# A change to a kernel

A Trainium2 kernel in Tile. Each change is traced through the code before it is run; then its result is given, and at the end why.

## The inputs

The reference program's inputs, by name, type and shape:

~~~text
L0_attn_src: float32 [4, 1024, 128]
L0_attn_ln1_g: float32 [128]
L0_attn_ln1_b: float32 [128]
L0_attn_ln2_g: float32 [128]
L0_attn_ln2_b: float32 [128]
L0_attn_W1: float32 [128, 512]
L0_attn_b1: float32 [512]
L0_attn_W2: float32 [512, 128]
L0_attn_b2: float32 [128]
L0_ffn_gate_w: float32 [8, 128]
L0_ffn_w1: float32 [8, 512, 128]
L0_ffn_b1: float32 [8, 512]
L0_ffn_w2: float32 [8, 128, 512]
L0_ffn_b2: float32 [8, 128]
L0_ffn_sw1: float32 [512, 128]
L0_ffn_sb1: float32 [512]
L0_ffn_sw2: float32 [128, 512]
L0_ffn_sb2: float32 [128]
L0_c: float32 [4, 128]
L0_wmod: float32 [128, 768]
~~~

## The kernel

This version passes the check below. Parts that the changes do not touch are left out, as marked.

~~~python
from contextlib import ExitStack
import concourse.bass as bass
import concourse.tile as tile
from concourse import mybir
from concourse._compat import with_exitstack
from concourse.masks import make_identity
F32 = mybir.dt.float32
BF16 = mybir.dt.bfloat16
I32 = mybir.dt.int32
AF = mybir.ActivationFunctionType
ALU = mybir.AluOpType
AX = mybir.AxisListType
P = 128
D = 128
B, S = 4, 1024
H, DH = 16, 8
W = 32
QT_N = 64
F = 512
NF = F // P
E = 8
BT = 4
GR = 256
SOON = 5
NSOON = (2 * 512 * SOON - E * (GR - 1)) // GR
REST = 2 * 4096 - NSOON * GR
NBIG = (REST // P - E) // 2
NSMALL = REST // P + E - 1 - 2 * NBIG
NLATE = NBIG + NSMALL
NG = NSOON + NLATE
LIST = 4096 + GR
ROWS = E * LIST + E * GR
WROW = F + NF * D + NF
TPB = S // P
NT = B * TPB
NBLK = NT // BT
LATE = NBLK - 3
EPS = 1e-5
MASKED = -1e9
# ... lines 40 to 58 left out
):
    nc = tc.nc
    cp = ctx.enter_context(tc.tile_pool(name="const", bufs=1))
    def const(name, shape, dtype=F32):
        return cp.tile(shape, dtype, tag=name, name=name)
    one = ctx.enter_context(tc.tile_pool(name="one", bufs=1))
    two = ctx.enter_context(tc.tile_pool(name="two", bufs=2))
    small = ctx.enter_context(tc.tile_pool(name="small", bufs=3))
# ... lines 67 to 69 left out
    def load_x(b, half):
        t0 = b * TPB + half * BT
        nc.sync.dma_start(xr[:, t0 : t0 + BT, :], x_v[b][:, half * BT : (half + 1) * BT, :])
    load_x(0, 0)
    ct = two.tile([P, B], F32, tag="yg", name="ct", bufs=3)
    nc.sync.dma_start(ct, c_t)
    wm = two.tile([P, 6 * D], F32, tag="ex", name="wm", bufs=3)
# ... lines 77 to 83 left out
    psb = ctx.enter_context(tc.tile_pool(name="psb", bufs=3, space=bass.MemoryType.PSUM))
    pss = ctx.enter_context(tc.tile_pool(name="pss", bufs=1, space=bass.MemoryType.PSUM))
    shared_bank = ctx.enter_context(tc.tile_pool(name="psq", bufs=1, space=bass.MemoryType.PSUM)).tile(
        [P, 512], F32, tag="shared", name="shared_bank"
    )
    engines = mybir.EngineType
    ctx.enter_context(
        tc.manual_schedule(
            engines={engines.PE, engines.DVE, engines.Activation, engines.Pool, engines.SP}
        )
    )
    def bank(name, shape=None):
        return pss.tile(shape or [P, 512], F32, tag="bank", name=name)
    def bcast(v, n=BT):
        return v.unsqueeze(1).to_broadcast([P, n, D])
    ones_p = const("ones_p", [P, P], BF16)
    tri_p = const("tri_p", [P, P], BF16)
    nc.vector.memset(ones_p, 1.0)
    def warm(n):
        for k in range(n):
            nc.tensor.matmul(
                shared_bank, lhsT=ones_p, rhs=ones_p.unsqueeze(1).to_broadcast([P, BT, P]),
                start=True, stop=True,
            )
    warm(14)
    ident = const("ident", [P, P])
    make_identity(nc, ident)
    sc = const("sc", [P, B])
    nc.scalar.activation(sc, ct, AF.Silu)
    scb = one.tile([P, BT * P], F32, tag="x1t", name="scb").rearrange("p (b q) -> p b q", q=P)
    nc.vector.tensor_copy(scb, sc.unsqueeze(2).to_broadcast([P, B, P]))
    nhalf = const("nhalf", [P, BT])
    nc.gpsimd.memset(nhalf, -0.5)
    identb = const("identb", [P, P], BF16)
    nc.vector.tensor_copy(identb, ident)
    blk = const("blk", [P, 4])
    nc.vector.tensor_reduce(
        blk, ident.rearrange("p (g j d) -> p j g d", j=4, d=DH), AX.XY, ALU.max
    )
    SUB, PARTS, SPAN = 16, 3, 3 * W
    RQ = SUB + PARTS
    near = const("near", [P, 3, SPAN], BF16)
    far = const("far", [P, 8, P], BF16)
    def mask_rows(rows, first):
        for sign in (1, -1):
            nc.gpsimd.affine_select(
                out=rows, in_=rows, pattern=[[sign * first, rows.shape[1]], [-sign, rows.shape[2]]],
                compare_op=ALU.is_ge, fill=MASKED, base=W, channel_multiplier=sign,
            )
    def make_near():
        nc.gpsimd.memset(near[0:32, :, :], 0.0)
        mask_rows(near[0:32, :, :], 32)
    def make_far():
        nc.gpsimd.memset(far[0:32, :, :], 1.0)
        nc.gpsimd.memset(far[0:SUB, :, :], 0.0)
        mask_rows(far[0:SUB, :, :], SUB)
    def to_groups(rows):
        for g in range(1, 4):
            nc.sync.dma_start(rows[32 * g : 32 * (g + 1), :, :], rows[0:32, :, :])
    DV = DH + 1
    v9s = [const(f"v9{i}", [P, TPB, H // 2, 3, DV]) for i in range(2)]
    def of_heads(v9, t):
        return v9[:, t, :, 0:3:2, 0:DH]
# ... lines 147 to 149 left out
    hot = two.tile([P, SUB], F32, tag="yg", name="hot", bufs=3)
    nc.vector.tensor_reduce(hot, ident.rearrange("p (b r) -> p r b", r=SUB), AX.X, ALU.max)
    h2t = const("h2t", [P, NT * P])
    SETS = 8
    lists = tc.dram_tile([ROWS, D + 2], F32, name="lists")
# ... lines 155 to 157 left out
    blanks = [
        two.tile([P, SETS, D + 2], F32, tag="wg", name=f"blank{k}", bufs=4) for k in range(3)
    ]
    def whole(rows):
        return rows.bitcast(I32)
    def make_blank(k):
        nc.gpsimd.memset(blanks[k], 0.0)
    def make_lists():
# ... lines 166 to 170 left out
        nc.gpsimd.iota(
            list_of, pattern=[[LIST, E]], base=0, channel_multiplier=0,
            allow_small_or_imprecise_dtypes=True,
        )
        nc.gpsimd.iota(
            place_of, pattern=[[2 * BT * P, NBLK], [1, BT]], base=0, channel_multiplier=2 * BT,
            allow_small_or_imprecise_dtypes=True,
        )
    def clear_lists(e):
# ... lines 180 to 184 left out
        r0 = min(e, E) * LIST + max(e - E, 0) * SETS * P
        end = r0 + (LIST if e < E else SETS * P)
        while r0 < end:
            n = min(SETS, (end - r0) // P)
            nc.sync.dma_start(
                lists[r0 : r0 + n * P, :].rearrange("(p n) c -> p n c", n=n), blank[:, 0:n, :]
            )
            r0 += n * P
    make_near()
    to_groups(near)
    make_far()
    g1 = const("g1", [P, D])
    nc.sync.dma_start(g1, ln1_g.partition_broadcast(P))
    b1f = const("b1f", [P, D])
    nc.sync.dma_start(b1f, ln1_b.partition_broadcast(P))
    fb2 = two.tile([P, D], F32, tag="xt", name="fb2")
    nc.sync.dma_start(fb2, ffb2.partition_broadcast(P))
    gb2 = two.tile([P, 2, D], F32, tag="yg", name="gb2", bufs=3)
    nc.sync.dma_start(gb2[:, 0, :], ln2_g.partition_broadcast(P))
    nc.sync.dma_start(gb2[:, 1, :], ln2_b.partition_broadcast(P))
    f1 = const("f1", [P, F])
    nc.sync.dma_start(f1, ffw1)
    f2 = const("f2", [P, NF, D])
    nc.sync.dma_start(f2, ffw2.rearrange("(c p) d -> p c d", p=P))
    fb1 = const("fb1", [P, NF])
    nc.sync.dma_start(fb1, ffb1)
    gate = const("gate", [P, E])
    nc.sync.dma_start(gate, gate_t)
    for b in range(1, B):
        load_x(b, 0)
        load_x(b, 1)
    b2e = const("b2e", [E + 1, D])
    nc.sync.dma_start(b2e, b2)
    ws = const("ws", [P, WROW])
    nc.sync.dma_start(ws, wcat[E * P : (E + 1) * P, :])
    to_groups(far)
    stats = {}
    BY_SCALAR = "b"
    def measure(src, tag):
        st = small.tile([P, BT, 6], F32, tag="st", name=f"st_{tag}")
        mv = small.tile([P, BT, 2], F32, tag="mv", name=f"mv_{tag}")
        rs = small.tile([P, BT], F32, tag="rs", name=f"rs_{tag}")
        for t in range(BT):
            nc.vector.bn_stats(st[:, t, :], src[:, t, :])
        for t in range(BT):
            nc.vector.bn_aggr(mv[:, t, :], st[:, t, :])
        nc.gpsimd.tensor_scalar(rs, mv[:, :, 1], EPS, None, ALU.add)
        nc.gpsimd.tensor_tensor(rs, rs, nhalf, ALU.pow)
        nm = None
        if tag[0] in BY_SCALAR:
            nm = small.tile([P, BT], F32, tag="nmean", name=f"nm_{tag}")
            nc.gpsimd.tensor_scalar(nm, mv[:, :, 0], -1.0, None, ALU.mult)
            nc.gpsimd.tensor_tensor(nm, nm, rs, ALU.mult)
        stats[tag] = mv, rs, nm
    def apply(dst, src, tag):
        mv, rs, nm = stats.pop(tag)
        for t in range(BT):
            if nm is not None:
                nc.scalar.activation(
                    dst[:, t, :], src[:, t, :], AF.Identity,
                    bias=nm[:, t : t + 1], scale=rs[:, t : t + 1],
                )
                continue
            nc.vector.tensor_scalar(
                dst[:, t, :], src[:, t, :], mv[:, t, 0:1], rs[:, t : t + 1], ALU.subtract, ALU.mult
            )
    def wide_bank(name):
        return psb.tile([P, 2, 512], F32, tag="big", name=name)[:, 0, :]
    def turned(dst, src, scale, shift, name, space=bank):
        pt = space(name)
        for t in range(BT):
            nc.tensor.transpose(pt[:, t * P : (t + 1) * P], src[:, t, :], ident)
        nc.scalar.activation(dst, pt, AF.Identity, bias=shift, scale=scale)
    modt = const("modt", [P, 4, B])
    mod = const("mod", [P, B, 3, D])
    early = one.tile([P, NF * BT * P], F32, tag="hf", name="early")
    early = early.rearrange("p (s b a d) -> p s b a d", s=2, b=B, d=D)
    raw, signs = early[:, 0, :, :, :], early[:, 1, :, :, :]
    def modulation_columns():
        pm = bank("pmt")
        for k, a in enumerate((0, 1, 3, 4)):
            nc.tensor.matmul(
                pm[:, k * B : (k + 1) * B], lhsT=wm[:, a * D : (a + 1) * D], rhs=sc,
                start=True, stop=True,
            )
        pm = pm[:, 0 : 4 * B].rearrange("p (k b) -> p k b", b=B)
        nc.vector.tensor_copy(modt, pm)
        for k in (1, 3):
            nc.vector.tensor_scalar(modt[:, k, :], modt[:, k, :], 1.0, None, ALU.add)
    def modulation_rows():
        pm = psb.tile([P, B, 2, D], F32, tag="big", name="pmr")
        for b in range(B):
            for k, a in enumerate((2, 5)):
                nc.tensor.matmul(
                    pm[:, b, k, :], lhsT=scb[:, b, :], rhs=wm[:, a * D : (a + 1) * D],
                    start=True, stop=True, skip_group_check=True,
                )
        return pm
    def modulation_raw(pm):
        nc.scalar.activation(raw, pm, AF.Copy, scale=4.0)
    def modulation_signs():
        nc.vector.tensor_scalar(signs, raw, 0.0, 0.5, ALU.is_ge, ALU.subtract)
    def modulation_sizes():
        nc.vector.tensor_tensor(raw, raw, signs, ALU.mult)
    def modulation_gates():
        for k, dst in ((1, mod[:, :, 2, :]), (0, raw[:, :, 0, :])):
            nc.vector.scalar_tensor_tensor(
                dst, raw[:, :, k, :], 0.5, signs[:, :, k, :], ALU.max, ALU.mult
            )
    def modulation_maps():
        for k in range(2):
            g = gb2[:, k, :].unsqueeze(1).to_broadcast([P, B, D])
            nc.vector.tensor_tensor(mod[:, :, k, :], raw[:, :, 0, :], g, ALU.mult)
    heads = {}
    normed = {}
    def half_of(b, half):
        t0 = b * TPB + half * BT
        return xr[:, t0 : t0 + BT, :]
    def measure_x(b, half):
        measure(half_of(b, half), f"a{b}_{half}")
    def apply_x(b, half):
        if (b, half) == (0, 1):
            n4 = two.tile([P, BT, D], F32, tag="y", name="n4_0_1")
        else:
            n4 = one.tile([P, BT, D], F32, tag="n4", name=f"n4_{b}_{half}")
        apply(n4, half_of(b, half), f"a{b}_{half}")
        normed[b, half] = n4
    def keys(b, half):
        if half == 0:
            heads[b] = (
                two.tile([P, S], F32, tag="kt", name=f"kt{b}"),
                two.tile([P, 4, S], F32, tag="ks", name=f"ks{b}"),
                two.tile([P, 2 * TPB - 2, H // 2, 3, DV], F32, tag="win", name=f"win{b}"),
            )
        kt, ks, _ = heads[b]
        cols = slice(half * BT * P, (half + 1) * BT * P)
        turned(
            kt[:, cols], normed.pop((b, half)), modt[:, 1, b : b + 1], modt[:, 0, b : b + 1],
            f"pk{b}_{half}",
        )
    def spread_keys(b, half, j):
        kt, ks, _ = heads[b]
        cols = slice(half * BT * P, (half + 1) * BT * P)
        if j < 2:
            nc.vector.tensor_scalar(ks[:, j, cols], kt[:, cols], blk[:, j : j + 1], None, ALU.mult)
        else:
            nc.scalar.activation(ks[:, j, cols], kt[:, cols], AF.Copy, scale=blk[:, j : j + 1])
    def make_v(b, half):
        v9 = v9s[b % 2]
        kt = heads[b][0]
        pt = bank(f"pv{b}_{half}")
        for t in range(BT):
            cols = slice((half * BT + t) * P, (half * BT + t + 1) * P)
            nc.tensor.transpose(pt[:, t * P : (t + 1) * P], kt[:, cols], ident)
        pt = pt.rearrange("p (t h s d) -> p t h s d", h=H // 2, s=2, d=DH)
        for s in range(2):
            nc.scalar.copy(
                v9[:, half * BT : (half + 1) * BT, :, 2 * s, 0:DH], pt[:, :, :, s, :]
            )
        if half:
# ... lines 345 to 351 left out
    def window(t, qi):
        return min(max(t * P + qi * QT_N - W, 0), S - P)
    def offset(t, qi):
        return (t * P + qi * QT_N - window(t, qi)) // W
    nms, nqs, exps, pos = {}, {}, {}, {}
    def scores(i):
        b, t = divmod(i, TPB)
        kt, ks, _ = heads[b]
        ps = [psb.tile([P, 2, 512], F32, tag="big", name=f"s_{i}_{gp}") for gp in range(2)]
        heads_of = lambda g: ps[g // 2][:, g % 2, 0 : 4 * SPAN].rearrange("p (j k) -> p j k", k=SPAN)
        tiles = []
        for c in range(4):
            q0 = t * P + c * W
            k0 = min(max(q0 - W, 0), S - SPAN)
            for g in range(4):
                rows = slice(W * g, W * (g + 1))
                tiles.append((heads_of(g)[W * c : W * (c + 1), :, :], rows, q0, k0))
        for to, rows, q0, k0 in tiles:
            u = (q0 - k0) // W
            mark = nc.tensor.matmul(
                to, lhsT=identb[rows, rows],
                rhs=near[rows, u, :].unsqueeze(1).to_broadcast([W, 4, SPAN]),
                start=True, stop=False, skip_group_check=True,
            )
        small_done["s", i] = mark
        for to, rows, q0, k0 in tiles:
            nc.tensor.matmul(
                to, lhsT=kt[rows, q0 : q0 + W], rhs=ks[rows, :, k0 : k0 + SPAN],
                start=False, stop=True, skip_group_check=True,
            )
        scored[i] = ps
        spare[i] = ps[0][:, :, 4 * SPAN : 512]
    def peaks(i):
        nm = small.tile([P, H], F32, tag="nm", name=f"nm{i}")
        ps = scored.pop(i)
        for gp in range(2):
            nc.vector.tensor_reduce(
                nm[:, 8 * gp : 8 * gp + 8].rearrange("p (g j) -> p g j", g=2),
                ps[gp][:, :, 0 : 4 * SPAN].rearrange("p g (j k) -> p g j k", k=SPAN),
                AX.X, ALU.max, negate=True,
            )
        maxes[i] = nm
    small_done, scored, maxes, spare = {}, {}, {}, {}
    def parts_of(i):
        nm = maxes.pop(i)
        parts = npads[i % 2].rearrange("p j (g r) -> p r g j", r=32)[:, SUB:RQ, :, :]
        rest = small.tile([P, H], F32, tag="rest", name=f"rest{i}")
        by_group = lambda v: v.rearrange("p (g j) -> p g j", j=4)
        nc.gpsimd.tensor_copy(parts[:, 0, :, :], by_group(nm))
        nc.gpsimd.tensor_tensor(by_group(rest), by_group(nm), parts[:, 0, :, :], ALU.subtract)
        nc.gpsimd.tensor_copy(parts[:, 1, :, :], by_group(rest))
        nc.gpsimd.tensor_tensor(
            parts[:, 2, :, :], by_group(rest), parts[:, 1, :, :], ALU.subtract
        )
    def maxima(i):
        if i + 1 < NT:
            pq = spare.pop(i + 1)
        else:
            pq = psb.tile([P, 2, 512], F32, tag="big", name="pq")[:, :, 4 * SPAN : 512]
        pq = pq.bitcast(BF16)
        for j in range(4):
            half = slice(j % 2 * P, (j % 2 + 1) * P)
            nc.tensor.transpose(pq[:, j // 2, half], npads[i % 2][:, j, :], identb)
        nqs[i] = two.tile([P, 4, P], BF16, tag="nq", name=f"nq{i}")
        nc.scalar.copy(nqs[i].rearrange("p (a j) q -> p a (j q)", a=2), pq)
    def exponentials(i):
        b, t = divmod(i, TPB)
        kt, ks, _ = heads[b]
        nq = nqs.pop(i)
        ps = [psb.tile([P, 2, 4, 2, QT_N], F32, tag="big", name=f"st_{i}_{gp}") for gp in range(2)]
        both = offset(t, 0) == offset(t, 1)
        for qi in range(1 if both else 2):
            mine = slice(0, 2) if both else slice(qi, qi + 1)
            for k in range(QT_N // SUB):
                w, sub = 2 * offset(t, qi) + k, slice(SUB * k, SUB * (k + 1))
                for g in range(4):
                    rows = slice(32 * g, 32 * g + RQ)
                    mark = nc.tensor.matmul(
                        ps[g // 2][:, g % 2, :, mine, sub],
                        lhsT=far[rows, w, :],
                        rhs=nq.rearrange("p j (a q) -> p j a q", a=2)[rows, :, mine, sub],
                        start=k == 0 and qi == 0, stop=False, skip_group_check=True,
                    )
        small_done["e", i] = mark
        for qi in range(2):
            q0, k0 = t * P + qi * QT_N, window(t, qi)
            for g in range(4):
                rows = slice(32 * g, 32 * (g + 1))
                nc.tensor.matmul(
                    ps[g // 2][:, g % 2, :, qi, :],
                    lhsT=kt[rows, k0 : k0 + P], rhs=ks[rows, :, q0 : q0 + QT_N],
                    start=False, stop=True, skip_group_check=True,
                )
        exps[i] = ps
    def evaluate(i, gp):
        ex = two.tile([P, 2, 4, 2, QT_N], F32, tag="ex", name=f"ex_{i}_{gp}", bufs=3)
        nc.scalar.activation(ex, exps[i][gp], AF.Exp)
        exps[i, gp] = ex
    blocks = {}
    def values(i):
# ... lines 452 to 454 left out
        for r in range(2):
            for qi in range(2):
                w = 2 * t + qi
                edge = w == 0 or w == 2 * TPB - 1
                v = v9[:, t, :, :, :] if edge else win[:, w - 1, :, :, :]
                for s in (1, 0):
                    for c in range(4):
                        h = 8 * r + 2 * c + s
                        own = v[:, h // 2, s : 2 * s + 1, :].rearrange("p s d -> p (s d)")
                        gp, g2, j = h // 8, h // 4 % 2, h % 4
                        nc.tensor.matmul(
                            o[32 * c : 32 * c + DV * (s + 1), r, qi * QT_N : (qi + 1) * QT_N],
                            lhsT=own, rhs=exps[i, gp][:, g2, j, qi, :],
                            start=s == 1 and r == 0 and qi == 0, stop=s == 0, skip_group_check=True,
                        )
        pos[i] = one.tile([P, 2, P], F32, tag="ot", name=f"ot{i}")
        nc.scalar.copy(pos[i], o)
    def turn_values(i):
        b, t = divmod(i, TPB)
        o = shared_bank[:, 256:512]
        ot = pos.pop(i)
        for r in range(2):
            nc.tensor.transpose(o[:, r * P : (r + 1) * P], ot[:, r, :], ident)
        o = o.rearrange("p (c r) -> p c r", r=32)[:, :, 0 : 2 * DV]
        o = o.rearrange("p c (s d) -> p c s d", d=DV)
        if i % BT == 0:
            blocks[i // BT] = two.tile([P, BT, D], F32, tag="y", name=f"y{i // BT}")
        y = blocks[i // BT][:, i % BT, :].rearrange("p (h s d) -> p h s d", s=2, d=DH)
        rd = small.tile([P, H // 2, 2], F32, tag="rd", name=f"rd{i}")
# ... lines 484 to 489 left out
    def x_of(m):
        return xr[:, m * BT : (m + 1) * BT, :]
    def mod_of(m, k):
        return mod[:, m * BT // TPB, k, :]
    def measure_y(m):
        measure(blocks[m], f"b{m}")
    def apply_y(m):
        x1 = two.tile([P, BT, D], F32, tag="x1", name=f"x1_{m}")
        apply(x1, blocks.pop(m), f"b{m}")
        kept[m] = (x1,)
    def turn(m, space=bank):
        (x1,) = kept[m]
        x1t = one.tile([P, BT * P], F32, tag="x1t", name=f"x1t_{m}")
        turned(x1t, x1, g1t, b1t, f"px1_{m}", space)
        nc.gpsimd.tensor_tensor(x1, x1, bcast(g1), ALU.mult)
        nc.gpsimd.tensor_tensor(x1, x1, bcast(b1f), ALU.add)
        nc.gpsimd.tensor_tensor(x_of(m), x_of(m), bcast(mod_of(m, 1)), ALU.add)
        hf = one.tile([P, NF, BT * P], F32, tag="hf", name=f"hf_{m}")
        kept[m] = x1, x1t, hf
    def widen(m, c):
        x1, x1t, hf = kept[m]
        pf = bank(f"pf{m}_{c}")
        nc.tensor.matmul(pf, lhsT=f1[:, c * P : (c + 1) * P], rhs=x1t, start=True, stop=True)
        nc.scalar.activation(hf[:, c, :], pf, AF.Relu, bias=fb1[:, c : c + 1])
    def widen_pair(m, c0):
        _, x1t, hf = kept[m]
        pf = psb.tile([P, 2, BT * P], F32, tag="big", name=f"pf{m}_{c0}")
        for c in range(2):
            w = f1[:, (c0 + c) * P : (c0 + c + 1) * P]
            nc.tensor.matmul(pf[:, c, :], lhsT=w, rhs=x1t, start=True, stop=True)
        for c in range(2):
            bias = fb1[:, c0 + c : c0 + c + 1]
            nc.scalar.activation(hf[:, c0 + c, :], pf[:, c, :], AF.Relu, bias=bias)
    def narrow(m, space=bank):
        x1, _, hf = kept[m]
        pg = space(f"pg{m}").rearrange("p (t d) -> p t d", d=D)
        for t in range(BT):
            for c in range(NF):
                nc.tensor.matmul(
                    pg[:, t, :], lhsT=hf[:, c, t * P : (t + 1) * P], rhs=f2[:, c, :],
                    start=c == 0, stop=c == NF - 1,
                )
        kept[m] = x1, pg
    def add_ff(m):
        x1, pg = kept[m]
        nc.vector.tensor_tensor(x1, x1, pg, ALU.add)
    def measure_ff(m):
        measure(kept[m][0], f"c{m}")
    def apply_ff(m):
        x1, _ = kept[m]
        apply(x1, x1, f"c{m}")
        nc.gpsimd.tensor_tensor(x1, x1, bcast(mod_of(m, 0)), ALU.mult)
    def add_x(m):
        nc.vector.tensor_tensor(x_of(m), x_of(m), kept[m][0], ALU.add)
        measure(x_of(m), f"d{m}")
    def apply_x2(m):
        apply(kept[m][0], x_of(m), f"d{m}")
    def turn_again(m, space=bank):
        x1, _ = kept.pop(m)
        b = m * BT // TPB
        turned(
            h2t[:, m * BT * P : (m + 1) * BT * P], x1, modt[:, 3, b : b + 1], modt[:, 2, b : b + 1],
            f"ph{m}", space,
        )
    routing = {}
    def corner(name):
        return shared_bank
    def score_experts(m, space=bank):
        lg = space(f"pl{m}")[:, 0 : BT * E].rearrange("p (t e) -> p t e", e=E)
        for t in range(BT):
            cols = slice((m * BT + t) * P, (m * BT + t + 1) * P)
            nc.tensor.matmul(lg[:, t, :], lhsT=h2t[:, cols], rhs=gate, start=True, stop=True)
        routing[m] = lg
    def start_route(m):
        lg = routing[m]
        mx = small.tile([P, BT], F32, tag="mx", name=f"mx{m}")
        nc.vector.tensor_reduce(mx, lg, AX.X, ALU.max, negate=True)
        pr = small.tile([P, BT, E], F32, tag="pr", name=f"pr{m}")
        nc.vector.tensor_tensor(pr, lg, mx.unsqueeze(2).to_broadcast([P, BT, E]), ALU.add)
        routing[m] = pr
    def route_exp(m):
        nc.scalar.activation(routing[m], routing[m], AF.Exp)
    def route(m):
        pr = routing[m]
        sm = small.tile([P, BT], F32, tag="sm", name=f"sm{m}")
        nc.vector.tensor_reduce(sm, pr, AX.X, ALU.add)
        nc.vector.reciprocal(sm, sm)
        nc.vector.tensor_tensor(pr, pr, sm.unsqueeze(2).to_broadcast([P, BT, E]), ALU.mult)
        four = [P, BT, E, E]
        other, own = pr.unsqueeze(2).to_broadcast(four), pr.unsqueeze(3).to_broadcast(four)
        gt = small.tile(four, BF16, tag="gt", name=f"gt{m}", bufs=1)
        eq = small.tile(four, BF16, tag="eq", name=f"eq{m}", bufs=1)
        nc.vector.tensor_tensor(gt, other, own, ALU.is_gt)
        nc.vector.tensor_tensor(eq, other, own, ALU.is_equal)
        nc.vector.tensor_tensor(eq, eq, tri.unsqueeze(1).to_broadcast(four), ALU.mult)
        nc.vector.tensor_tensor(gt, gt, eq, ALU.add)
        rk = small.tile([P, BT, E], F32, tag="rk", name=f"rk{m}")
        nc.vector.tensor_reduce(rk, gt, AX.X, ALU.add)
        nc.vector.scalar_tensor_tensor(
            we[:, m * BT : (m + 1) * BT, 0:E], rk, 2.0, pr, ALU.is_lt, ALU.mult
        )
        mine = small.tile([P, BT, E], BF16, tag="mine", name=f"mine{m}", bufs=2)
        nc.vector.tensor_scalar(mine, rk, 2.0, None, ALU.is_lt)
        upto = small.tile([P, BT + 1, E], BF16, tag="upto", name=f"upto{m}", bufs=2)
        if m == 0:
            nc.vector.memset(upto[:, 0, :], 0.0)
        else:
            nc.vector.tensor_copy(upto[:, 0, :], counted[m - 1][:, BT, :])
        for t in range(BT):
            nc.vector.tensor_tensor(upto[:, t + 1, :], upto[:, t, :], mine[:, t, :], ALU.add)
        counted[m] = upto
        routing[m] = rk, pr, mine
    counted, listed, mapped = {}, {}, []
    def turn_back(m, space=bank):
        pt = space(f"pb{m}")
        for t in range(BT):
            cols = slice((m * BT + t) * P, (m * BT + t + 1) * P)
            nc.tensor.transpose(pt[:, t * P : (t + 1) * P], h2t[:, cols], ident)
        pt = pt.rearrange("p (t d) -> p t d", d=D)
        rows2 = [
            two.tile([P, BT, D + 2], F32, tag=f"row{k}", name=f"row{m}_{k}") for k in range(2)
        ]
        for k in range(2):
            nc.scalar.copy(rows2[k][:, :, 0:D], pt)
        listed[m] = rows2
    def count(m, space=bank):
        _, _, mine = routing[m]
        both = space(f"pc{m}")
        pc = both[:, 0 : BT * E]
        flat = lambda v: v.rearrange("p t e -> p (t e)")
        nc.tensor.matmul(pc, lhsT=tri_p, rhs=flat(mine), start=True, stop=False)
        nc.tensor.matmul(pc, lhsT=ones_p, rhs=flat(counted[m][:, 0:BT, :]), start=False, stop=True)
        if m in (SOON - 1, NBLK - 1):
            pn = both[:, BT * E : (BT + 1) * E]
            nc.tensor.matmul(pn, lhsT=ones_p, rhs=counted[m][:, BT, :], start=True, stop=True)
            mapped.append(pn)
        routing[m] = (*routing[m], pc.rearrange("p (t e) -> p t e", e=E))
    def locate(m):
        rk, pr, _, pc = routing[m]
        at_row = small.tile([P, BT, E], F32, tag="at_row", name=f"at_row{m}")
        nc.vector.tensor_tensor(
            at_row, pc, list_of.unsqueeze(1).to_broadcast([P, BT, E]), ALU.add
        )
        routing[m] = rk, pr, at_row
    def address(m):
        rk, pr, at_row = routing.pop(m)
        rowf = small.tile([P, 2, BT], F32, tag="rowf", name=f"rowf{m}")
        rowi = small.tile([P, 2, BT], I32, tag="rowi", name=f"rowi{m}")
        for k in range(2):
            row = listed[m][k]
            for v, dst in ((at_row, rowf[:, k, :]), (pr, row[:, :, D])):
                own = small.tile([P, BT, E], F32, tag="own", name=f"own{m}_{k}")
                nc.vector.scalar_tensor_tensor(own, rk, float(k), v, ALU.is_equal, ALU.mult)
                nc.vector.tensor_reduce(dst, own, AX.X, ALU.add)
            nc.vector.tensor_scalar(
                whole(row)[:, :, D + 1], place_of[:, m * BT : (m + 1) * BT], float(k * BT), None,
                ALU.add,
            )
        nc.vector.tensor_copy(rowi, rowf)
        listed[m] = listed[m], rowi
    sent = []
    def alone(inst, group, why):
        tc.declare_no_dep(inst, group=group, reason=why)
        tc.add_to_no_dep_group(group, inst)
    between = const("between", [P, 1])
    def apart():
        nc.gpsimd.memset(between, 0.0)
    def send_one(m, t, k, i=None, part=None):
        rows2, rowi = listed[m]
        apart()
        go_out = nc.gpsimd.indirect_dma_start(
            out=lists, out_offset=bass.IndirectOffsetOnAxis(ap=rowi[:, k, t : t + 1], axis=0),
            in_=rows2[k][:, t, :], in_offset=None,
        )
        alone(go_out.ins, "lists", "every row of the lists is written by one token")
        sent.append(go_out.ins)
        mark = small_done.get((part, i if part == "s" else i and i - 2))
        if mark is not None:
            tc.add_manual_dep(
                go_out.ins, mark.ins.name,
                mybir.DependencyInfo(mybir.DependencyClass.Sync, mybir.DependencyReason.DATA),
                reason="no scatter beside TensorE's small products",
            )
    def send(m, t):
        for k in range(2):
            if (t, k) in unsent.get(m, [(t, k)]):
                send_one(m, t, k)
    order, smalls = [(k, 2) for k in range(NSOON)], 0
    for k in range(NBIG):
        order.append((k, 2))
        while (smalls + 1) * NBIG <= (k + 1) * NSMALL:
            order.append((NBIG + smalls, 1))
            smalls += 1
    begins_soon = const("begins_soon", [P, 2, NSOON], I32)
    begins = const("begins", [P, 2, NLATE], I32)
    def start_map():
        big = two.tile([P, 2 * BT * P], F32, tag="ex", name="map", bufs=3)
# ... lines 687 to 692 left out
        ):
            nc.gpsimd.iota(
                v, pattern=[[by, v.shape[1]]], base=base, channel_multiplier=0,
                allow_small_or_imprecise_dtypes=True,
            )
        pn = mapped.pop()
        nc.vector.tensor_copy(big[:, 128 : 128 + E], pn)
        mapped.append((big, steps, names, number, ahead))
    def in_front(pairs, first, sums):
        nc.vector.tensor_tensor(sums, tri, pairs.unsqueeze(1).to_broadcast([P, E, E]), ALU.mult)
        nc.vector.tensor_reduce(first, sums, AX.X, ALU.add)
# ... lines 704 to 721 left out
    def soon_map():
        big, steps, names, number, ahead = mapped[0]
# ... lines 724 to 744 left out
        spread(
            big, own, whose, names[:, 0:E], [(slice(0, NSOON), origin)], ahead[:, 0:NSOON],
            begins_soon,
        )
        nc.vector.tensor_scalar(used, first, -1.0, float(NSOON), ALU.mult, ALU.add)
        nc.vector.scalar_tensor_tensor(used, used, 0.0, full, ALU.max, ALU.min)
        nc.vector.tensor_scalar(used, used, float(GR), None, ALU.mult)
        nc.vector.tensor_tensor(base, list_of, used, ALU.add)
    def rest():
        pn, big = mapped.pop(), mapped[0][0]
        nc.vector.tensor_tensor(big[:, 128 : 128 + E], pn, big[:, 312 : 312 + E], ALU.subtract)
    def make_map():
        ((big, steps, names, number, ahead),) = mapped
# ... lines 758 to 784 left out
        done = big[:, 456 : 456 + NLATE * E].rearrange("p (g e) -> p g e", e=E)
        kinds = slice(0, NBIG), slice(NBIG, NLATE)
        for k, own in enumerate(kinds):
            size = [P, own.stop - own.start, E]
            nc.vector.tensor_tensor(
                done[:, own, :], last[:, k, :].unsqueeze(1).to_broadcast(size),
                number[:, own].unsqueeze(2).to_broadcast(size), ALU.is_le,
            )
        whose = big[:, 200 : 200 + NLATE]
        nc.vector.tensor_reduce(whose, done, AX.X, ALU.add)
        origin = big[:, 232 : 232 + 2 * (E + 1)].rearrange("p (k e) -> p k e", k=2)
        for k, size in enumerate((GR, P)):
            nc.vector.scalar_tensor_tensor(
                origin[:, k, 0:E], first[:, k, :], float(-size), base, ALU.mult, ALU.add
            )
        nc.vector.scalar_tensor_tensor(
# ... lines 801 to 810 left out
    def after(get, others):
        for inst in others:
            tc.add_manual_dep(
                get.ins, inst.name,
                mybir.DependencyInfo(mybir.DependencyClass.Sync, mybir.DependencyReason.DATA),
                reason="the rows of the lists are there",
            )
    def fetch(g):
        k, n = order[g]
        table = begins_soon if g < NSOON else begins
        row = nc.sync.value_load(table[0:1, 0, k : k + 1], min_val=0, max_val=ROWS - n * P)
        whose = nc.sync.value_load(table[0:1, 1, k : k + 1], min_val=0, max_val=(E - 1) * P)
        def weights_of():
            wg = two.tile([P, WROW], F32, tag="wg", name=f"wg{g}", bufs=4)
            return wg, nc.sync.dma_start(wg, wcat[bass.ds(whose, P), :])
# ... lines 826 to 828 left out
        xg = two.tile([P, 2, D + 2], F32, tag="xg", name=f"xg{g}", bufs=6)[:, 0:n, :]
        get = nc.sync.dma_start(
            xg, lists[bass.ds(row, n * P), :].rearrange("(p j) c -> p j c", p=P)
        )
        if g < NSOON:
# ... lines 834 to 840 left out
    def turn_rows(g):
        xg, _ = fetched[g]
        n = order[g][1]
        pt = shared_bank[:, 0 : n * P]
        for j in range(n):
            nc.tensor.transpose(pt[:, j * P : (j + 1) * P], xg[:, j, 0:D], ident)
        xt = two.tile([P, GR], F32, tag="xt", name=f"xt{g}")[:, 0 : n * P]
        nc.scalar.copy(xt, pt)
        turned_rows[g] = xt
    def group_up(g):
        _, wg = fetched[g]
        xt = turned_rows.pop(g)
        n = order[g][1]
        hg = two.tile([P, NF, GR], F32, tag="win", name=f"hg{g}")[:, :, 0 : n * P]
        ph = psb.tile([P, NF, GR], F32, tag="big", name=f"ph{g}")[:, :, 0 : n * P]
        for c in range(NF):
            nc.tensor.matmul(
                ph[:, c, :], lhsT=wg[:, c * P : (c + 1) * P], rhs=xt, start=True, stop=True
            )
        for c in range(NF):
# ... lines 861 to 864 left out
    def group_down(g):
        xg, wg = fetched.pop(g)
        hg = hidden.pop(g)
        n = order[g][1]
        py = bank(f"pyg{g}", [P, GR // P, D])
        for j in range(n):
            for c in range(NF):
                nc.tensor.matmul(
                    py[:, j, :], lhsT=hg[:, c, j * P : (j + 1) * P],
                    rhs=wg[:, F + c * D : F + (c + 1) * D], start=c == 0, stop=c == NF - 1,
                )
        yg = two.tile([P, GR // P, D], F32, tag="yg", name=f"yg{g}", bufs=3)
        for j in range(n):
            nc.vector.tensor_scalar(yg[:, j, :], py[:, j, :], xg[:, j, D : D + 1], None, ALU.mult)
        places = small.tile([P, 2, BT], I32, tag="rowi", name=f"places{g}")
        for j in range(n):
            to = places[:, 0, j : j + 1]
            nc.gpsimd.tensor_copy(to, whole(xg)[:, j, D + 1 : D + 2])
            go_out = nc.gpsimd.indirect_dma_start(
                out=results, out_offset=bass.IndirectOffsetOnAxis(ap=to, axis=0),
                in_=yg[:, j, :], in_offset=None,
            )
            alone(go_out.ins, "results", "a result has a place of its own, or one nobody reads")
            arrived.append(go_out.ins)
    read_back = {}
    def read(m, parts=1):
        if m == 0:
            read_back[0] = two.tile([P, 4, 2, BT, D], F32, tag="ks", name="back0")
        if m < 4:
            back = read_back[0][:, m, :, :, :]
        else:
            back = two.tile([P, 2, BT, D], F32, tag="wg", name=f"back{m}", bufs=4)
        n = 2 * BT * P
        rows = results[m * n : (m + 1) * n, :].rearrange("(p k t) d -> p k t d", k=2, t=BT)
        for i in range(parts):
            own = slice(i * BT // parts, (i + 1) * BT // parts)
            get = nc.sync.dma_start(back[:, :, own, :], rows[:, :, own, :])
            if m == 0 and i == 0:
                for inst in arrived:
                    tc.add_manual_dep(
# ... lines 905 to 911 left out
    def store(m, own):
        b, half = divmod(m, TPB // BT)
        nc.sync.dma_start(
            out_v[b][:, half * BT + own.start : half * BT + own.stop, :], x_of(m)[:, own, :]
        )
    def add_pair(m):
        y = read_back[m, "own"]
        nc.gpsimd.tensor_tensor(y[:, 0, :, :], y[:, 0, :, :], y[:, 1, :, :], ALU.add)
        paired.add(m)
    paired = set()
    def combine(m, parts=1):
# ... lines 923 to 925 left out
        for i in range(parts):
            own = slice(i * n, (i + 1) * n)
            y0, y1, xs = y[:, 0, own, :], y[:, 1, own, :], x_of(m)[:, own, :]
            if m not in paired:
# ... lines 930 to 935 left out
    def combine_on_top(m, parts):
        y = read_back[m, "own"]
        py = weights.pop((m, "sum"))
        for k in range(2):
            nc.tensor.matmul(
                py.rearrange("p t d -> p (t d)"), lhsT=ident,
                rhs=y[:, k, :, :].rearrange("p t d -> p (t d)"),
                start=False, stop=k == 1, skip_group_check=True,
            )
        n = BT // parts
        for i in range(parts):
            own = slice(i * n, (i + 1) * n)
            y0, xs = y[:, 0, own, :], x_of(m)[:, own, :]
            nc.vector.tensor_tensor(y0, py[:, own, :], bcast(mod_of(m, 2), n), ALU.mult)
            nc.vector.tensor_tensor(xs, xs, y0, ALU.add)
            store(m, own)
    def up(m):
        if m < LATE:
            hg = two.tile([P, NF, BT * P], F32, tag="ks", name=f"hs{m}")
        elif m == NBLK - 1:
            hg = one.tile([P, NF, BT * P], F32, tag="hf", name=f"hs{m}")
        else:
            if m == LATE:
                hidden["late"] = two.tile([P, 2, NF, BT * P], F32, tag="ks", name="hs_late")
            hg = hidden["late"][:, m - LATE, :, :]
        for c0 in range(0, NF, 2):
            ph = psb.tile([P, 2, BT * P], F32, tag="big", name=f"phs{m}_{c0}")
            for c in range(c0, c0 + 2):
                nc.tensor.matmul(
                    ph[:, c - c0, :], lhsT=ws[:, c * P : (c + 1) * P],
                    rhs=h2t[:, m * BT * P : (m + 1) * BT * P], start=True, stop=True,
                )
            for c in range(c0, c0 + 2):
                b = F + NF * D + c
                nc.scalar.activation(
                    hg[:, c, :], ph[:, c - c0, :], AF.Gelu, bias=ws[:, b : b + 1]
                )
        hidden[m, "shared"] = hg
    weights = {}
    def weigh(m):
        pw = shared_bank[0 : E + 1, :]
        for t in range(BT):
            nc.tensor.transpose(pw[:, t * P : (t + 1) * P], we[:, m * BT + t, :], ident)
        if m % 2 == 0:
            weights[m // 2] = two.tile([E + 1, 2, BT * P], F32, tag="kt", name=f"wt{m}")
        nc.scalar.copy(weights[m // 2][:, m % 2, :], pw)
    def down(m, space=bank):
        hg = hidden.pop((m, "shared"))
        wt = weights[m // 2][:, m % 2, :]
        py = space(f"py{m}").rearrange("p (t d) -> p t d", d=D)
        for t in range(BT):
            nc.tensor.matmul(
                py[:, t, :], lhsT=wt[:, t * P : (t + 1) * P], rhs=b2e, start=t == 0, stop=False,
                skip_group_check=True,
            )
        for t in range(BT):
            for c in range(NF):
                nc.tensor.matmul(
                    py[:, t, :], lhsT=hg[:, c, t * P : (t + 1) * P],
                    rhs=ws[:, F + c * D : F + (c + 1) * D],
                    start=False, stop=c == NF - 1, skip_group_check=True,
                )
        weights[m, "sum"] = py
    def settle(m):
        py = weights.pop((m, "sum"))
        acc = two.tile([P, BT, D], F32, tag="y", name=f"acc{m}")
        nc.vector.tensor_tensor(acc, py, bcast(mod_of(m, 2)), ALU.mult)
        nc.vector.tensor_tensor(x_of(m), x_of(m), acc, ALU.add)
    places = {}
    def at(i, place, f, *args):
        places.setdefault((i, place), []).append(lambda: f(*args))
# ... lines 1007 to 1021 left out
            at(i + 3 + 4 * half, "A", apply_x, b, half)
            at(i + 3 + 4 * half, "w", keys, b, half)
            for j in range(4):
                at(i + 3 + 4 * half, "a", spread_keys, b, half, j)
            at(i + 4 + 4 * half, "a", make_v, b, half)
    SENDS = ((0, 0), (0, 3), (1, 2), (2, 0))
    unsent = {}
    for m in range(NBLK):
        q = m * BT
        at(q + 7, "A", measure_y, m)
        at(q + 7, "B", apply_y, m)
        at(q + 8, "b", turn, m)
        at(q + 8, "d", widen, m, 0)
        at(q + 9, "a", widen, m, 1)
        at(q + (10 if m < 4 else 9), "w", widen, m, 2)
        at(q + 10, "b", widen, m, 3)
        at(q + 10, "d", narrow, m)
        at(q + 11, "A", add_ff, m)
        at(q + 11, "B", measure_ff, m)
        at(q + 12, "B", apply_ff, m)
        at(q + 13, "c", add_x, m)
        at(q + 14, "B", apply_x2, m)
        at(q + 15, "a", turn_again, m)
        at(q + 15, "d", score_experts, m)
        at(q + 16, "A", start_route, m)
        at(q + (17 if m < 4 else 16), "b", route_exp, m)
        at(q + 17, "B", route, m)
        at(q + 17, "c", turn_back, m)
        at(q + 18, "a", count, m)
        at(q + 18, "B", locate, m)
        at(q + 18, "B", address, m)
        if m == SOON - 1:
            at(q + 18, "B", start_map)
        i, left = q + (20 if m < 4 else 19), [(t, k) for t in range(BT) for k in range(2)]
        while left and i < NT + 3:
            for part, n in zip("se", SENDS[i % 4]):
                for t, k in left[:n]:
                    at(i, part, send_one, m, t, k, i, part)
                left = left[n:]
            i += 1
        unsent[m] = left
    for e in range(E + 2):
        at(4 + 6 * e // 5, "C", clear_lists, e)
        if e < 2:
            at(4 + 6 * e // 5, "C", make_blank, e + 1)
    measure_x(0, 0)
    modulation_columns()
    pmr = modulation_rows()
    apply_x(0, 0)
    keys(0, 0)
    for j in range(4):
        spread_keys(0, 0, j)
    modulation_raw(pmr)
    warm(5)
    measure_x(0, 1)
    for i in range(2):
        nc.vector.memset(npads[i], 0.0)
# ... lines 1079 to 1094 left out
        def go(place):
            for f in places.pop((i, place), ()):
                f()
        now, before = 0 <= i - 3 < NT, 0 <= i - 2 < NT
# ... lines 1099 to 1125 left out
    def post(n=1):
        for _ in range(min(n, len(queue))):
            send_one(*queue.pop(0))
    queue = [(m, t, k) for m in range(NBLK - 3) for t, k in unsent[m]]
    def place(m):
        locate(m)
        if m == NBLK - 1:
            rest()
        address(m)
        queue.extend((m, t, k) for t, k in unsent[m])
    work = [0, -1, NSOON]
    def fetch_some():
        while work[0] < min(work[1] + 4 + (work[1] < 0), work[2]):
            fetch(work[0])
            work[0] += 1
    def fetch_soon():
        post(2 * BT * SOON - len(sent))
        fetch_some()
    def fetch_late():
        post(len(queue))
        work[2] = NG
        fetch_some()
    def group():
        g = work[1]
        if g < 0:
            turn_rows(0)
            turn_rows(1)
            group_up(0)
        else:
            if g + 2 < NG:
                turn_rows(g + 2)
            if g + 1 < NG:
                group_up(g + 1)
            group_down(g)
        work[1] += 1
        fetch_some()
    add_ff(6)
    turn_again(5, wide_bank)
    weigh(0)
    measure_y(7)
    measure_ff(6)
    soon_map()
    apply_y(7)
    up(0)
    post()
    post()
    weigh(1)
    turn(7, wide_bank)
    up(1)
    apply_ff(6)
    score_experts(5, corner)
    start_route(5)
    route_exp(5)
    post()
    post()
    route(5)
    down(0)
    fetch_soon()
    post()
    add_x(6)
    widen_pair(7, 0)
    post()
    post()
    weigh(2)
    post()
    post()
    widen_pair(7, 2)
    settle(0)
    apply_x2(6)
    down(1, wide_bank)
    turn_back(5, wide_bank)
    count(5, corner)
    place(5)
    narrow(7, wide_bank)
    post()
    turn_again(6, wide_bank)
    group()
    add_ff(7)
    measure_ff(7)
    apply_ff(7)
    add_x(7)
    post()
    group()
    score_experts(6, corner)
    start_route(6)
    route_exp(6)
    settle(1)
    up(2)
    post()
    group()
    up(3)
    post()
    post()
    post()
    post()
    weigh(3)
    down(2, wide_bank)
    route(6)
    count(6, corner)
    turn_back(6, wide_bank)
    place(6)
    apply_x2(7)
    group()
    group()
    settle(2)
    weigh(4)
    post()
    turn_again(7, wide_bank)
    post()
    post()
    post()
    score_experts(7, corner)
    start_route(7)
    route_exp(7)
    route(7)
    down(3, wide_bank)
    post()
    post()
    post()
    count(7, corner)
    turn_back(7, wide_bank)
    place(7)
    group()
    post()
    group()
    post()
    make_map()
    post()
    up(4)
    fetch_late()
    group()
    group()
    settle(3)
    group()
    post()
    post()
    down(4, wide_bank)
    settle(4)
    while work[1] < NG:
        group()
    for m in range(NBLK):
        read(m, 2 if m == 0 else 1)
    up(5)
    weigh(5)
# ... lines 1270 to 1273 left out
    up(7)
    down(6, corner)
    combine(0, 2)
    combine(1)
    for m in range(2, 7):
        add_pair(m)
    down(7, wide_bank)
    for m in range(2, 7):
        combine(m)
    combine_on_top(7, 2)
def kernel(**inputs):
# ... lines 1285 to 1289 left out
    ffn = lambda k: a["L0_ffn_" + k]
    w1 = np.concatenate([ffn("w1"), ffn("sw1")[None]]).transpose(0, 2, 1)
    w2 = np.concatenate([ffn("w2"), ffn("sw2")[None]]).transpose(0, 2, 1)
    b1 = np.concatenate([ffn("b1"), ffn("sb1")[None]])
    split = lambda v: v.reshape(E + 1, NF, P, -1).transpose(0, 2, 1, 3).reshape((E + 1) * P, -1)
    given = {
# ... lines 1296 to 1305 left out
        "wcat": np.concatenate([w1.reshape((E + 1) * P, F), split(w2), split(b1)], axis=1),
        "b2": np.concatenate([ffn("b2"), ffn("sb2")[None]]),
        "c_t": a["L0_c"].T,
        "wmod": a["L0_wmod"],
# ... lines 1310 to 1312 left out
    for name, v in given.items():
        v = np.ascontiguousarray(v)
        arrays[f"in_{name}"] = v
        args.append(
            nc.dram_tensor(f"in_{name}", v.shape, mybir.dt.from_np(v.dtype), kind="ExternalInput").ap()
        )
    args.append(nc.dram_tensor("out_0", (B, S, D), F32, kind="ExternalOutput").ap())
# ... lines 1320 to 1324 left out
~~~

## The check

Each version is built for the chip and then run in the instruction-level simulator with its race detector on. The run must end, and the outputs must be finite and agree with the reference within bounds. A version can fail by a data race, a semaphore race, a deadlock, NaN or inf, wrong values, a read of memory that it has not written, or a refusal by the build. The simulator fills memory that was never written with NaN and refuses most reads of bytes that still belong to an earlier tile. Tile gives a tile its slot at its first write; tiles of one tag take their slots in the order in which the code first writes them, while other ready work may be reordered; a deadlock over slots is found when the kernel is built.

## Change 1, to the kernel above

~~~diff
--- before.py
+++ after.py
@@ -106,7 +106,8 @@
                 start=True, stop=True,
             )
     warm(14)
-    ident = const("ident", [P, P])
+    ident_gate = const("ident_gate", [P, D + E])
+    ident, gate = ident_gate[:, 0:D], ident_gate[:, D : D + E]
     make_identity(nc, ident)
     sc = const("sc", [P, B])
     nc.scalar.activation(sc, ct, AF.Silu)
@@ -208,7 +209,6 @@
     nc.sync.dma_start(f2, ffw2.rearrange("(c p) d -> p c d", p=P))
     fb1 = const("fb1", [P, NF])
     nc.sync.dma_start(fb1, ffb1)
-    gate = const("gate", [P, E])
     nc.sync.dma_start(gate, gate_t)
     for b in range(1, B):
         load_x(b, 0)
@@ -554,12 +554,27 @@
     routing = {}
     def corner(name):
         return shared_bank
-    def score_experts(m, space=bank):
-        lg = space(f"pl{m}")[:, 0 : BT * E].rearrange("p (t e) -> p t e", e=E)
-        for t in range(BT):
-            cols = slice((m * BT + t) * P, (m * BT + t + 1) * P)
-            nc.tensor.matmul(lg[:, t, :], lhsT=h2t[:, cols], rhs=gate, start=True, stop=True)
-        routing[m] = lg
+    def take_rows(m, t0=0, n=2):
+        if t0 == 0:
+            listed[m] = [
+                two.tile([P, BT, D + size], F32, tag=f"row{k}", name=f"row{m}_{k}")
+                for k, size in enumerate((E, 2))
+            ]
+        if n == BT:
+            pt = psb.tile([P, 2, 512], F32, tag="big", name=f"pl{m}")
+        else:
+            pt = bank(f"pl{m}_{t0}", [P, 1, 512])
+        pt = pt[:, :, 0 : 2 * (D + E)].rearrange("p b (t c) -> p b t c", t=2)
+        for t in range(n):
+            cols = slice((m * BT + t0 + t) * P, (m * BT + t0 + t + 1) * P)
+            nc.tensor.matmul(
+                pt[:, t // 2, t % 2, :], lhsT=h2t[:, cols], rhs=ident_gate, start=True, stop=True
+            )
+        row = listed[m][0][:, t0 : t0 + n, :]
+        nc.vector.tensor_copy(row.rearrange("p (b t) c -> p b t c", t=2), pt)
+        routing[m] = listed[m][0][:, :, D : D + E]
+    def second_rows(m):
+        nc.scalar.copy(listed[m][1][:, :, 0:D], listed[m][0][:, :, 0:D])
     def start_route(m):
         lg = routing[m]
         mx = small.tile([P, BT], F32, tag="mx", name=f"mx{m}")
@@ -600,18 +615,6 @@
         counted[m] = upto
         routing[m] = rk, pr, mine
     counted, listed, mapped = {}, {}, []
-    def turn_back(m, space=bank):
-        pt = space(f"pb{m}")
-        for t in range(BT):
-            cols = slice((m * BT + t) * P, (m * BT + t + 1) * P)
-            nc.tensor.transpose(pt[:, t * P : (t + 1) * P], h2t[:, cols], ident)
-        pt = pt.rearrange("p (t d) -> p t d", d=D)
-        rows2 = [
-            two.tile([P, BT, D + 2], F32, tag=f"row{k}", name=f"row{m}_{k}") for k in range(2)
-        ]
-        for k in range(2):
-            nc.scalar.copy(rows2[k][:, :, 0:D], pt)
-        listed[m] = rows2
     def count(m, space=bank):
         _, _, mine = routing[m]
         both = space(f"pc{m}")
@@ -1042,17 +1045,17 @@
         at(q + 13, "c", add_x, m)
         at(q + 14, "B", apply_x2, m)
         at(q + 15, "a", turn_again, m)
-        at(q + 15, "d", score_experts, m)
+        at(q + 15, "d", take_rows, m, 0, BT)
         at(q + 16, "A", start_route, m)
         at(q + (17 if m < 4 else 16), "b", route_exp, m)
         at(q + 17, "B", route, m)
-        at(q + 17, "c", turn_back, m)
+        at(q + 17, "c", second_rows, m)
         at(q + 18, "a", count, m)
         at(q + 18, "B", locate, m)
         at(q + 18, "B", address, m)
         if m == SOON - 1:
             at(q + 18, "B", start_map)
-        i, left = q + (20 if m < 4 else 19), [(t, k) for t in range(BT) for k in range(2)]
+        i, left = q + 19, [(t, k) for t in range(BT) for k in range(2)]
         while left and i < NT + 3:
             for part, n in zip("se", SENDS[i % 4]):
                 for t, k in left[:n]:
@@ -1173,7 +1176,7 @@
     turn(7, wide_bank)
     up(1)
     apply_ff(6)
-    score_experts(5, corner)
+    take_rows(5, 0, BT)
     start_route(5)
     route_exp(5)
     post()
@@ -1193,7 +1196,7 @@
     settle(0)
     apply_x2(6)
     down(1, wide_bank)
-    turn_back(5, wide_bank)
+    second_rows(5)
     count(5, corner)
     place(5)
     narrow(7, wide_bank)
@@ -1206,7 +1209,7 @@
     add_x(7)
     post()
     group()
-    score_experts(6, corner)
+    take_rows(6, 0, BT)
     start_route(6)
     route_exp(6)
     settle(1)
@@ -1222,7 +1225,7 @@
     down(2, wide_bank)
     route(6)
     count(6, corner)
-    turn_back(6, wide_bank)
+    second_rows(6)
     place(6)
     apply_x2(7)
     group()
@@ -1234,7 +1237,7 @@
     post()
     post()
     post()
-    score_experts(7, corner)
+    take_rows(7, 0, BT)
     start_route(7)
     route_exp(7)
     route(7)
@@ -1243,7 +1246,7 @@
     post()
     post()
     count(7, corner)
-    turn_back(7, wide_bank)
+    second_rows(7)
     place(7)
     group()
     post()
~~~

### Trace

1. The diff, hunk by hunk.
 - `ident` and `gate` become columns 0..127 and 128..135 of one const tile `ident_gate` [P, 136].
 - The separate `gate` tile goes; its DMA stays.
 - `score_experts` becomes `take_rows`. It takes one `psb` "big" tile (two banks) when n == BT and runs four matmuls against `ident_gate`. One DVE copy then fills `listed[m][0]`, tag `row0`, now [P, 4, 136]; `row1` stays [P, 4, 130].
 - `second_rows` copies 128 columns from row0 to row1.
 - `turn_back` goes.
 - In the loop, `take_rows` runs at q+15, `second_rows` at q+17, and sends start at q+19 for every m.
 - In the tail, blocks 5, 6 and 7 get the same replacements.

2. Who writes `ident_gate`? `make_identity(nc, ident)` writes 128 columns, and `nc.sync.dma_start(gate, gate_t)` writes the other 8. The matmul operand `rhs=ident_gate` reads both, and both writes are traced before the first `take_rows`. Earlier readers of `ident` touch disjoint columns. Tile tracks the read-after-write, so this closes. `blk` and `hot` rearrange a 128-column slice, which keeps its shape.

3. The matmul. Output `pt[:, t // 2, t % 2, :]` is 136 fp32 = 544 B. Two per bank take 1088 B of 2048 B, so t=0,1 lie in bank 0 and t=2,3 in bank 1. The Trainium skill's PSUM page says a first matmul clears only written-bits over the bank, not data. Each group here is a single matmul, so t=1's `start=True` cannot harm t=0's finished result. Product: h2t columns transposed times [I | gate] gives token rows and logits together. Both are SBUF operands in fp32, and the PSUM output is fp32. Legal.

4. The copy. `row.rearrange("p (b t) c -> p b t c", t=2)` is [P, 2, 2, 136] and matches `pt`. DVE has one PSUM input and an SBUF output. All 136 columns of row0 are written. `second_rows` reads columns 0..127 on ScalarE, after that copy by dependency.

5. Are the logits read before they are overwritten? `address` writes column D (`pr` weight) and D+1 (place) of `listed[m][0]`, which were logits 0 and 1. `start_route` reads `lg` at q+16 and `address` runs at q+18. In the tail `start_route(5)` also precedes `place(5)`. Closed; columns D+2..D+7 still hold logits 2..7 when sent.

6. Slots of `row0`, two buffers. `take_rows(m)` at 4m+15 needs block m-2 sent. Its sends start at 4m+11. By `SENDS` the counts are 2 at 4m+11, 0 at 4m+12, 3 at 4m+13 and 3 at 4m+14, which makes 8. All are issued before 4m+15. First trip: m=2 at 23, block 0 sent at 19..22. Last in the loop: m=4 at 31, block 2 sent at 27..30. This closes.

7. Slots in the tail. Block 3 is sent at 31..34, so `take_rows(5)` can start. Block 4 starts at 35, outside `i < NT + 3`, so all 8 sends stay queued. Four posts precede `fetch_soon`, whose `post(40 - 36)` sends the other four. `take_rows(6)` follows. After `place(5)`, posts before `take_rows(7)` number 1+1+1+4+1+3 = 11, and block 5's eight are first in the queue. Closed.

8. The extra "big" tile, three slots. `take_rows` writes it and one DVE copy releases it. In the loop, place "d" stands among scores, maxima and exponentials, whose calls are left out (lines 1099 to 1125). No cycle can be formed from the printed lines. In the tail the copy is traced directly after the matmuls, before any further "big" tile.

9. Now the consumer of row0 that the diff does not touch, `send_one`: `in_=rows2[k][:, t, :]` with `out=lists`. `lists` is `tc.dram_tile([ROWS, D + 2]`, so 130 words per row. For k=1 the source is 130 words. For k=0 the source is now 136 words. Is there a line that cuts it? None: the slice is the full last axis, and `send_one` is printed whole.

10. The effect. An index r addresses word 130·r. A source of 136 words reaches words 130r..130r+135, which is row r plus words 0..5 of row r+1. Those six words take logits 2..7. Who else writes row r+1? `locate` and `address` place tokens consecutively in an expert's list, so r+1 normally belongs to the next token. That token may be another partition of the same DMA, the k=1 DMA, or a later t.

11. Does anything order the two writes? `alone(go_out.ins, "lists", "every row of the lists is written by one token")` takes the DMAs out of each other's dependencies, and its stated reason is now false. The Trainium skill's DMA page says that nothing orders DMAs across the sixteen engines, and that two on one engine may finish writing out of order. It also warns against a destination named more than once inside one DMA. The k=0 and k=1 scatters of one t are two DMAs with no wait between; `apart()` only puts a memset between their issues. So the overlap is unordered.

12. Could values still come out right? With strictly ascending writes, each later row would repair the six words, and an unused row's first words are not a place or a weight. That depends on completion order, which is not guaranteed. A builder that compares row widths would refuse 136 against 130 instead. The Trainium skill does not say whether such a check exists.

13. Space. row0 grows by 4·6·4 = 96 B, times two slots 192 B, a small amount; no sum is needed.

14. Weighing. Slots, banks and routing reads close. The fault is the 136-word source scattered to 130-word rows whose DMAs are declared independent. On the printed lines it is most directly a data race in `lists`. Refusal at build and wrong values are the alternatives. A pass remains possible if the width is taken from the destination, or if the overlap goes unnoticed and lands in ascending order. The forecast is a race.

Verdict before the run: it fails with a data race (chance of passing: 27 in 100).

### Result

The version failed with a data race.

~~~text
RaceCondition: Single-core race (core 0)
WRITE(lists_134) without proper synchronization with prior op WRITE(lists_134) that updates None to 16, but this WRITE only waited on None >= 0. Both are SDMA packets (numbered per (queue, engine) ring, over the whole run, in the order their producers registered them): prior is packet #3 on SWDGE queue 0 (qPoolDynamic) engine 0; current is packet #0 on SWDGE queue 0 (qPoolDynamic) engine 2: different SDMA engines of one queue, and nothing but a waited semaphore orders packets across engines. Remedy: wait the earlier DMA's semaphore before issuing the later one, or keep every packet of one dest [cut]
Prior Instruction I-3082 :  PL DMACopy wait:S[DMAHW0_49]>=160 out=[dt.float32@lists_134_set:[[130, 36864], [1, 130]]] in=[dt.float32@row0_0_2479_set:[[544, 128], [1, 136]], dt.int32@rowi0_2964_set:[[8, 128], [1, 1]], R[Pool_last_index_3080]] queue=qPoolDynamic mode=Copy oob_is_err=True cce_op=AluOpType.bypass single_packet=False ant_dge_precooked=False  update:S[DMASW0_49]+=16
Current Instruction I-3082 :  PL DMACopy wait:S[DMAHW0_49]>=160 out=[dt.float32@lists_134_set:[[130, 36864], [1, 130]]] in=[dt.float32@row0_0_2479_set:[[544, 128], [1, 136]], dt.int32@rowi0_2964_set:[[8, 128], [1, 1]], R[Pool_last_index_3080]] queue=qPoolDynamic mode=Copy oob_is_err=True cce_op=AluOpType.bypass single_packet=False ant_dge_precooked=False  update:S[DMASW0_49]+=16
Curr
~~~

## Trying a fix

Steps 9 to 11 found it: prior and current are one instruction, I-3082, whose source `row0_0` has 136 words against 130 in `lists_134`; its packets overlap on engines 0 and 2. The repair here cuts the source to 130 words, in `send_one`, since `row0` still needs its logits.

~~~diff
--- before.py
+++ after.py
@@ -663,5 +663,5 @@
         go_out = nc.gpsimd.indirect_dma_start(
             out=lists, out_offset=bass.IndirectOffsetOnAxis(ap=rowi[:, k, t : t + 1], axis=0),
-            in_=rows2[k][:, t, :], in_offset=None,
+            in_=rows2[k][:, t, 0 : D + 2], in_offset=None,
         )
         alone(go_out.ins, "lists", "every row of the lists is written by one token")
~~~

Each scatter then writes 130 words, exactly one row of `lists`, so packets for distinct rows no longer overlap and the reason given to `alone` holds again. `address` has put weight and place in columns D and D+1, inside the cut. No tile or instruction is added. The first run got past the build, so no slot deadlock was found there. What remains is a later fault hidden by this early race, in the left-out consumers or the values. Chance of passing: 85 in 100.

The patched version passed the check.

The pass confirms that the cut source ends the race, and the check found no second fault behind it; the patched version was not run on a chip. The patch cures the fault, adds no order and gives up nothing of the change. In the forecast, "Each scatter then writes 130 words" is false: each partition of the source supplies 130 words, and one scatter writes a row for each of them.

## Why change 1 failed

The deciding rule comes from the Trainium skill's DMA page: one DMA must name each destination element once, because no semaphore wait can go between two of its own writes. Before the change both row tiles were D + 2 wide, so the full-axis slice matched a row of `lists`. On a chip, that page's measurements of overlapping HBM rows show some of the earlier row's data kept.

The trace in hindsight. The forecast before the run was right. Step 9 decided it, and step 10 turned the width mismatch into six spilled words. The counts in steps 6, 7 and 13 hold when recounted.

Steps 11 and 14 rest mostly on separate DMAs declared independent. The reported pair lies inside one DMA, so `alone` is not what makes that pair race; step 10 allowed for this and step 11's warning about a destination named twice covers it. Step 12's doubt is settled: the build accepted the wider source. Step 8 rested on left-out lines; the patched version keeps that structure and passes.

To carry over. When a tile that feeds an indirect scatter is widened to carry extra columns, check every full-axis slice that sends it against the row width of the destination. A scatter whose rows overlap can race within one DMA, where no semaphore wait can help.
